# A change to a kernel

A Trainium2 kernel in raw Bass. Each change is traced through the code before it is run; then its result is given, and at the end why.

## The inputs

From the reference program:

~~~python
kernel_name = 'mk_flamingo_gated_d2_seqx_r8_6ca507'
~~~

The reference program's inputs, by name, type and shape:

~~~text
x: float32 [16, 128, 256]
ctx_2048: float32 [16, 128, 256]
mask_BxSx4224_bf0: bool [16, 128, 528]
g_xattn: float32 [2]
g_ffn: float32 [2]
L0_xattn_encoding: float32 [2, 1, 1, 256, 8]
L0_xattn_Wq: float32 [128, 128]
L0_xattn_bq: float32 [128]
L0_xattn_Wk: float32 [128, 128]
L0_xattn_bk: float32 [128]
L0_xattn_Wv: float32 [128, 128]
L0_xattn_bv: float32 [128]
L0_xattn_Wm: float32 [128, 128]
L0_xattn_bm: float32 [128]
L0_ffn_w1: float32 [1024, 256]
L0_ffn_w2: float32 [256, 1024]
L1_xattn_wq: float32 [256, 256]
L1_xattn_wk: float32 [256, 256]
L1_xattn_wv: float32 [256, 256]
L1_xattn_wo: float32 [256, 256]
L1_ffn_gate_w: float32 [8, 256]
L1_ffn_w_gate: float32 [8, 256, 176]
L1_ffn_w_up: float32 [8, 256, 176]
L1_ffn_w_down: float32 [8, 176, 256]
L1_ffn_sw_gate: float32 [256, 704]
L1_ffn_sw_up: float32 [256, 704]
L1_ffn_sw_down: float32 [704, 256]
L1_ffn_shared_gate_w: float32 [256, 1]
~~~

## The kernel

This version passes the check below. Parts that the changes do not touch are left out, as marked.

~~~python
from contextlib import ExitStack
import numpy as np
import concourse.bass as bass
from concourse import mybir
F32 = mybir.dt.float32
BF16 = mybir.dt.bfloat16
F16 = mybir.dt.float16
ALU = mybir.AluOpType
ACT = mybir.ActivationFunctionType
AX = mybir.AxisListType
P = 128
B = 16
D = 256
H, HD = 16, 8
INNER = 1024
# ... lines 16 to 21 stand in the diff
EPS = 1e-5
ROUND = 1.5 * 2.0 ** 23
NPART = 3
STACK = NPART * NPART * HD
ONES = float(np.array([0x3F803F80], np.uint32).view(np.float32)[0])
class At:
    def __init__(self, half, odd, rep=None):
        self.half, self.odd = half, odd
        self.rep = 2 * half + odd if rep is None else rep
    def plus(self, k):
        n = self.odd + k
        return At(self.half + n // 2, n % 2, self.rep + k)
    @property
    def b(self):
        return self.half * 2 + self.odd
    def count(self, per, more):
        return self.half * (2 * per) + (self.odd * per + more)
    def real(self):
        return 0 <= self.rep < B
def steps(eng, body, first, last, lead, tail, cut=None, between=None):
    for n in range(first, lead):
        body(At(n // 2, n % 2))
    marks = [lead] + [cut] * (cut is not None) + [B - tail]
    for k in range(len(marks) - 1):
        if k:
            between()
        with eng.Fori(marks[k] // 2, marks[k + 1] // 2) as half:
            body(At(half, 0, marks[k]))
            body(At(half, 1, marks[k] + 1))
    for n in range(B - tail, last):
        body(At(n // 2, n % 2))
def build(nc, a, out):
    ctx = ExitStack()
    with ctx:
# ... lines 56 to 59 left out
        class Arena:
            def __init__(self, name, words):
                self.t, self.words, self.at = sb(name, [P, words]), words, 0
            def __call__(self, shape, dt=F32, rows=P):
                n = int(np.prod(shape)) if dt is F32 else int(np.prod(shape)) // 2
                v = self.t[0:rows, self.at:self.at + n]
                self.at += n
                assert self.at <= self.words, (self.at, self.words)
# ... lines 68 to 73 left out
        first = Arena("first_arena", 15360)
        qst = first([2, H, D], BF16)
        kst = first([2, H, D], BF16)
        pT = first([8, 2 * D])
        vst = first([2, 2, H, 32])
        o_sb = first([4, D])
        first.at = 0
        wgu = first([2, 2 * HID])
        first.at = 0
        wd_hi = first([NCH, D], F16)
        wd_lo = first([NCH, D], F16)
        first.at = 2 * 2 * HID
        wd = first([NCH, D])
        wC = first([4, 2, D])
        second = Arena("second_arena", 2 * 2 * HID)
# ... lines 89 to 91 left out
        wgu_hi = second([2, 2 * HID], F16)
        wgu_lo = second([2, 2 * HID], F16)
# ... lines 94 to 111 left out
        hu = third([3, 512])
# ... lines 113 to 115 left out
        cmp_ = third([2, B * E * E])
        third.at = 9 * 512
        self_ = third([NCH * P], rows=3 * NCO)
        sel = third([NCH * P], BF16, rows=3 * NCO)
# ... lines 120 to 134 left out
        x_all = sb("x_all", [P, B, D])
# ... lines 136 to 143 left out
        tg = sb("tg", [P, 4])
        pair = [ctx.enter_context(nc.psum_tensor(f"pair{n}", [P, 1024], F32)) for n in range(3)]
        last2 = [ctx.enter_context(nc.psum_tensor(f"bank{n}", [P, 512], F32)) for n in range(6, 8)]
        bank = [pair[n // 2][:, (n % 2) * 512:(n % 2) * 512 + 512] for n in range(6)]
# ... lines 148 to 160 left out
        tb = sb("tb", [P, 8, B])
# ... lines 162 to 167 left out
        den = sb("den", [P, B])
# ... lines 169 to 179 left out
        rk = sb("rk", [P, 4, B, E])
        tri = sb("tri", [P, E * E])
        cf = sb("cf", [P, B, NCO])
# ... lines 183 to 248 left out
        s_hu = sem("up_taken")
        s_hh = sem("hidden_high_part")
        s_hl = sem("hidden_low_part")
# ... lines 252 to 256 left out
        s_cTs = sem("coefficients_turned_stored")
        s_g = sem("gate_done")
        s_u = sem("up_done")
        s_c = sem("coefficients_spread")
        s_si = sem("silu_done")
# ... lines 262 to 327 left out
        psG, psU, psC, acc = bank[4:6], bank[6:8], bank[0:2], pair[1][:, :]
        GU_PIECE, DN_PIECE = 2 * 2 * HID // 8, NCH * D // 8
        def rows_of(c):
            return min(P, HID - (c % NCH) * P)
        def slot(c):
            return c % NCH % 2
        def hu_slot(c):
            return 2 if c % NCH == NCH - 1 else c % NCH % 2
        def exists(g, c):
            return c >= 0 or not (isinstance(g, int) and g == 0)
        def wait_slot(eng, s_used, g, c):
            if exists(g, c - 2):
                eng.wait_ge(s_used, g * NCH + max(c - 1, min(c, 0)))
        class Chain:
# ... lines 342 to 347 left out
            def wait(self):
                self.eng.wait_ge(self.s, self.base + self.n)
        def apart(eng):
            eng.sem_inc(s_apart[eng.engine], 1)
        @block.sync
        def _(sp):
            def load_x(g):
                sp.dma_start(x_all[:, 4 * g:4 * g + 4, :],
                             a["x"][4 * g:4 * g + 4].rearrange("b s d -> s b d")).then_inc(s_x[g], 16)
            def load_ctx(at):
                if at.rep >= 2:
                    sp.wait_ge(s_v, at.count(1, -1))
                    apart(sp)
# ... lines 361 to 369 left out
            load_ctx(At(0, 0))
# ... lines 371 to 381 left out
            def load_stack(at, hf, half_way=lambda: None):
                if at.rep >= 2:
                    sp.wait_ge(s_st, at.count(16, -32 + 8 * hf + 8))
                    apart(sp)
                sp.wait_ge(s_qw[at.odd], at.half * 32 + 32)
                sp.wait_ge(s_kw[at.odd], at.half * 32 + 32)
                heads = slice(8 * hf, 8 * hf + 8)
# ... lines 389 to 402 left out
            def write_o(at):
                sp.wait_ge(s_oe, at.count(2, 2))
                apart(sp)
# ... lines 406 to 408 left out
            def compact(at):
                sp.wait_ge(s_ow, at.count(16, 16))
                apart(sp)
# ... lines 412 to 416 left out
            def step(at):
                last, nxt, two, three = at.plus(-1), at.plus(1), at.plus(2), at.plus(3)
                if nxt.real():
                    load_stack(nxt, 1)
                if two.real():
                    write_parts(two, 0)
                if at.real():
                    load_max(at, 1)
                if last.real():
                    write_o(last)
                if three.real():
                    load_ctx(three)
                if two.real():
                    write_parts(two, 1)
                rows = lambda: load_max(nxt, 0) if nxt.real() else None
                if two.real():
                    load_stack(two, 0, rows)
                else:
                    rows()
                if last.real():
                    compact(last)
            sp.wait_ge(s_pool0, 1)
            step(At(-1, 0))
            step(At(-1, 1))
            steps(sp, step, 0, B + 1, 4, 4)
# ... lines 442 to 444 left out
            sp.dma_start(wgu[:, :, :], a["wgu"]).then_inc(s_wD, 16)
# ... lines 446 to 458 left out
            steps(sp, load_keys, 0, B, 2, 2)
            for g in range(NG):
                sp.wait_ge(s_yD, g + 1)
                sp.dma_start(out[GROUP * g:GROUP * g + GROUP].rearrange("b s d -> s b d"),
                             x_all[:, GROUP * g:GROUP * g + GROUP, :]).then_inc(s_out, 16)
            sp.wait_ge(s_out, 16 * NG)
        @block.gpsimd
        def _(pool):
            ch = Chain(pool, s_pool0)
            ch(nc.gpsimd.memset(kst[64:96, :, :, :].bitcast(F32), ONES))
            ch.wait()
# ... lines 470 to 474 left out
            ch.wait()
            def power_of_variance(batches, after):
                pool.wait_ge(s_prep, after)
                n = batches.stop - batches.start
                nc.gpsimd.tensor_tensor(rstd[:, batches], rstd[:, batches], half_pow[:, 0:n],
                                        ALU.pow).then_inc(s_pool0, 1)
            power_of_variance(slice(0, 4), 1)
            def split(at, w, used, ready, written):
# ... lines 483 to 486 left out
                def done(ins, k):
                    ins.then_inc(s_pool, 1)
                    pool.wait_ge(s_pool, base + k)
                    if k in (1, 3):
                        apart(pool)
                r = res[:, w, :]
                done(nc.gpsimd.tensor_tensor(r, rt[:, w, 0, :], rt[:, w, 1, :], ALU.add), 1)
                done(nc.gpsimd.tensor_copy(parts[:, at.odd, w, 0, :], r), 2)
                done(nc.gpsimd.tensor_tensor(r, r, parts[:, at.odd, w, 0, :], ALU.subtract), 3)
                done(nc.gpsimd.tensor_copy(parts[:, at.odd, w, 1, :], r), 4)
                nc.gpsimd.tensor_tensor(parts[:, at.odd, w, 2, :], r, parts[:, at.odd, w, 1, :],
                                        ALU.subtract).then_inc(ready, 1)
            def divide(at):
                pool.wait_ge(s_rd, at.count(1, 1))
                if at.rep >= 1:
                    pool.wait_ge(s_wm, at.count(1, 0))
                nc.gpsimd.tensor_tensor(on[:, :], oc[:, 0, :], rden, ALU.mult)\
                  .then_inc(s_on, 1)
            def norms(batches, after):
                pool.wait_ge(s_b0, after)
                n = batches.stop - batches.start
                nc.gpsimd.tensor_tensor(rstd[:, batches], rstd[:, batches], half_pow[:, 0:n],
                                        ALU.pow)
                nc.gpsimd.tensor_tensor(tb[:, 3, batches], tb[:, 3, batches],
                                        half_pow[:, B:B + n], ALU.pow).then_inc(s_pool0, 1)
            def step(at):
                if at.plus(2).real():
                    split(at.plus(2), 1, s_ku, s_kp, s_kw)
                if at.plus(-2).real():
                    divide(at.plus(-2))
                if at.plus(3).real():
                    split(at.plus(3), 0, s_qu, s_qp, s_qw)
            split(At(0, 0), 0, s_qu, s_qp, s_qw)
# ... lines 520 to 529 stand in the diff
                nc.gpsimd.tensor_tensor(rstd[:, bass.ds(at.b, 1)], vard[:, 2 + at.odd:3 + at.odd],
                                        half_pow[:, 0:1], ALU.pow).then_inc(s_rsB, 1)
            def norm_b(at):
                pool.wait_ge(s_sq, at.count(1, 1))
                if at.rep >= 2:
                    pool.wait_ge(s_hi, at.count(1, -1))
                nc.gpsimd.tensor_tensor(nrm[:, at.odd:at.odd + 1], ssq[:, at.odd:at.odd + 1],
                                        half_pow[:, B:B + 1], ALU.pow).then_inc(s_nr, 1)
            def step_b(at):
                if at.real():
                    norm_b(at)
                if at.plus(-3).real():
                    rstd_b(at.plus(-3))
            steps(pool, step_b, 0, B + 3, 4, 4)
            pool.wait_ge(s_wS, 16)
            nc.gpsimd.tensor_copy(sel, self_).then_inc(s_sel, 1)
            def rstd_d(at):
                pool.wait_ge(s_vd, at.count(1, 1))
                if at.rep >= 2:
                    pool.wait_ge(s_xd, at.count(1, -1))
                nc.gpsimd.tensor_tensor(rstdd[:, at.odd:at.odd + 1], vard[:, at.odd:at.odd + 1],
                                        half_pow[:, 0:1], ALU.pow).then_inc(s_rsd, 1)
            steps(pool, rstd_d, 0, B, 2, 2)
        @block.scalar
        def _(act):
            act.wait_ge(s_cst, 16 * CONST_DMAS)
            nc.scalar.activation(tg[:, :], gates[:, :], ACT.Tanh).then_inc(s_act0, 1)
            def normalise(at):
                if at.rep >= 2:
                    act.wait_ge(s_q, at.count(1, -1))
                nc.scalar.activation(
                    xn[:, at.odd, :], x_all[:, bass.ds(at.b, 1), :].rearrange("p b d -> p (b d)"),
# ... lines 562 to 564 left out
            normalise(At(0, 0))
            normalise(At(0, 1))
# ... lines 567 to 603 left out
            def step(at):
                nxt, last, three = at.plus(1), at.plus(-1), at.plus(3)
                for slot in range(8):
                    if at.real():
                        exp(at, 2 * slot)
                        exp(at, 2 * slot + 1)
                    if slot == 1 and last.real():
                        store_o(last, 1)
                    if slot == 1 and at.real():
                        store_max(at, 1)
                    if slot == 3 and nxt.real():
                        store_v(nxt)
                    if slot == 2 and three.real():
                        normalise(three)
                    if slot == 5 and at.real():
                        store_o(at, 0)
                    if slot == 5 and nxt.real():
                        store_max(nxt, 0)
            step(At(-1, 1))
            act.wait_ge(s_prep, 6)
            steps(act, step, 0, B + 1, 2, 4)
# ... lines 625 to 633 left out
            def gelu(at):
# ... lines 635 to 637 left out
                nc.scalar.activation(h1[:, :], psH[at.odd], ACT.Gelu,
                                     scale=tb[:, 6, bass.ds(at.b, 1)]).then_inc(s_g1, 1)
# ... lines 640 to 667 left out
            act_b(At(-1, 0))
            act_b(At(-1, 1))
            steps(act, act_b, 0, B + 1, 4, 4)
            act.wait_ge(s_xB, B)
            flat = lambda t: t.rearrange("p a b -> p (a b)")
            def high_part(n, at, src, dst, size, scale):
                cols = bass.ds(at.count(size, -n * size), size)
                nc.scalar.activation(flat(dst)[:, cols], flat(src)[:, cols], ACT.Copy,
                                     scale=scale).then_inc(s_whi, 1)
            def act_c(at):
# ... lines 678 to 702 left out
                if 8 <= at.rep < 12:
                    high_part(8, at, wgu, wgu_hi, 2 * GU_PIECE, wsc[:, 2:3])
# ... lines 705 to 731 left out
            act_c(At(-1, 0))
            act_c(At(-1, 1))
            steps(act, act_c, 0, B + 3, 4, 4, 8, lambda: act.wait_ge(s_d0, PD_SCALES))
            act.wait_ge(s_rt, 1)
            nc.scalar.activation(rk[:, 0, :, :], rk[:, 0, :, :], ACT.Exp).then_inc(s_rta, 1)
            nc.scalar.activation(cf[:, :, E], lg[:, :, E], ACT.Exp, scale=-1.0).then_inc(s_rta, 1)
            def silu(g, c):
                n = rows_of(c)
                act.wait_ge(s_g, g * NCH + (c + 1))
                wait_slot(act, s_hu, g, c)
                nc.scalar.activation(gs[0:n, slot(c), :], psG[slot(c)][0:n, :], ACT.Silu,
                                     scale=wsc[0:n, 0:1]).then_inc(s_si, 1)
            def high_hidden(g, c):
                n = rows_of(c)
                act.wait_ge(s_hd, g * NCH + (c + 1))
                wait_slot(act, s_dn, g, c)
                nc.scalar.activation(hd_hi[0:n, slot(c), :], hu[0:n, hu_slot(c), :], ACT.Copy)\
                  .then_inc(s_hh, 1)
            def act_group(g):
                for c in range(NCH):
                    silu(g, c)
                    if not exists(g, 0 - 1) and c == 1:
                        for k in range(NG):
                            act.wait_ge(s_cT, k + 1)
                            nc.scalar.activation(cT[:, k * 512:k * 512 + 512],
                                                 bank[k].bitcast(BF16)[0:3 * NCO, 0:512], ACT.Copy)\
                              .then_inc(s_cTs, 1)
                    if exists(g, c - 1):
                        high_hidden(g, c - 1)
            act_group(0)
            with act.Fori(1, NG) as g:
                act_group(g)
            high_hidden(NG - 1, NCH - 1)
        @block.tensor
        def _(pe):
# ... lines 767 to 840 left out
            def step(at):
# ... lines 842 to 888 left out
            project_q(At(0, 0))
            pe.wait_ge(s_qu, 1)
            project_k(At(0, 0))
            pe.wait_ge(s_ku, 1)
            project_q(At(0, 1))
# ... lines 894 to 896 left out
            step(At(-1, 1))
            steps(pe, step, 0, B + 2, 4, 4)
# ... lines 899 to 945 left out
            step_b(At(-1, 0))
            step_b(At(-1, 1))
            steps(pe, step_b, 0, B + 2, 4, 4)
# ... lines 949 to 1015 left out
                    for e in range(2):
                        for c in range(2):
                            ins = nc.tensor.matmul(psO[:, e * P:e * P + P],
                                                   vc[:, at.odd, c, e * P:e * P + P],
                                                   pcT[:, c, :], start=(c == 0), stop=(c == 1))
                    ins.then_inc(s_oC, 1)
                if old.real():
                    pe.wait_ge(s_xd, old.count(1, 1))
                    if old.rep >= 1:
                        pe.wait_ge(s_lgs, old.count(1, 0))
                    for c in range(2):
                        ins = nc.tensor.transpose(psTd[:, c * P:c * P + P],
                                                  xd[:, old.odd, c * P:c * P + P], ident[:, :])
                    ins.then_inc(s_xdT, 1)
            def largest_weights():
                pe.wait_ge(s_d0, PD_COMBINED)
                pe.wait_ge(s_xdTs, 6)
                for k in range(2):
                    ins = nc.tensor.transpose(psWm[0:1, k * P:k * P + P], wmax[:, k:k + 1],
                                              ident[:, :])
                ins.then_inc(s_dP, 1)
                pe.wait_ge(s_d0, PD_ROW)
                nc.tensor.matmul(psWm[:, D:D + 2], onesf[0:1, :], wmaxr[0:1, :],
                                 start=True, stop=True).then_inc(s_dP, 1)
                pe.wait_ge(s_d0, PD_SCALES)
            step_c(At(-1, 0))
# ... lines 1042 to 1057 stand in the diff
                    ins.then_inc(done, 1)
            def spread(g, c):
                wait_slot(pe, s_hd, g, c)
                apart(pe)
                first_token, unit = (g * 512, c * P) if c >= 0 else (g * 512 - 512, (c + NCH) * P)
                nc.tensor.matmul(psC[slot(c)], sel[:, unit:unit + P],
                                 cT[:, bass.ds(first_token, 512)], start=True, stop=True)\
                  .then_inc(s_c, 1)
            def down(g, c):
                n, chunk = rows_of(c), c % NCH
                pe.wait_ge(s_hl, g * NCH + (c + 1))
                if chunk == 0 and exists(g, -1):
                    pe.wait_ge(s_yD, g)
                for t in range(GROUP):
                    tokens = slice(t * P, t * P + P)
                    for k, (h, w) in enumerate(((hd_hi, wd_hi), (hd_lo, wd_hi), (hd_hi, wd_lo))):
                        ins = nc.tensor.matmul(acc[:, t * D:t * D + D], h[0:n, slot(c), tokens],
                                               w[0:n, chunk, :],
                                               start=(chunk == 0 and t % 2 == 0 and k == 0),
                                               stop=(chunk == NCH - 1 and k == 2),
                                               skip_group_check=True)
                ins.then_inc(s_dn, 1)
            def pe_group(g):
                for c in range(NCH):
                    gate_up(g, c)
                    if not exists(g, -1) and c == 1:
                        pe.wait_ge(s_rt, RT_DONE)
                        for b in range(B):
                            ins = nc.tensor.transpose(
                                bank[b // 4].bitcast(BF16)[0:3 * NCO, (b % 4) * P:(b % 4) * P + P],
# ... lines 1088 to 1094 stand in the diff
                        down(g, c - 2)
            pe.wait_ge(s_sel, 1)
            pe.wait_ge(s_wlo, 8)
            pe.wait_ge(s_xlo, B)
            pe.wait_ge(s_lgs, B)
            pe_group(0)
            with pe.Fori(1, NG) as g:
                pe_group(g)
            spread(NG - 1, NCH - 1)
            down(NG - 1, NCH - 2)
            down(NG - 1, NCH - 1)
        @block.vector
        def _(dve):
            def statistics_of_input(b):
                if b % 4 == 0:
                    dve.wait_ge(s_x[b // 4], 16)
                nc.vector.bn_stats(bnst[:, b % 2, :], x_all[:, b, :]).then_inc(s_dve, 1)
                dve.wait_ge(s_dve, 2 * b + 1)
                nc.vector.bn_aggr(stat[:, b, :], bnst[:, b % 2, :]).then_inc(s_dve, 1)
            def add_eps(batches):
                dve.wait_ge(s_dve, 2 * batches.stop)
                nc.vector.tensor_scalar(rstd[:, batches], stat[:, batches, 1], EPS, None, ALU.add)\
                  .then_inc(s_prep, 1)
            n = 2 * B
            for b in range(4):
                statistics_of_input(b)
            add_eps(slice(0, 4))
# ... lines 1122 to 1125 left out
            nc.vector.tensor_scalar(wA[:, 5, :], wA[:, 5, :], tg[:, 0:1], None, ALU.mult)\
              .then_inc(s_prep, 1)
            dve.wait_ge(s_bm, 1)
            nc.vector.scalar_tensor_tensor(tgbm[:, :], smallA[:, 5:6], tg[:, 0:1], psM[:, 0:1],
                                           ALU.mult, ALU.add).then_inc(s_prep, 1)
# ... lines 1131 to 1133 left out
            tt, ts = nc.vector.tensor_tensor, nc.vector.tensor_scalar
            def minus_mean(batches):
                nc.vector.scalar_tensor_tensor(nmr[:, batches], stat[:, batches, 0], -1.0,
                                               rstd[:, batches], ALU.mult, ALU.mult)\
                  .then_inc(s_prep, 1)
            def rotate(at, w, made, used, ready):
# ... lines 1140 to 1142 left out
                for i in range(2):
                    ins = nc.vector.scalar_tensor_tensor(
                        rt[:, w, i, :], psM[:, i * D:i * D + D],
                        smallA[:, 2 * w + i:2 * w + i + 1], rot[:, i, :], ALU.add, ALU.mult)
                ins.then_inc(used, 1)
            def maximum(at, n):
# ... lines 1149 to 1152 left out
                nc.vector.tensor_reduce(
                    nmax[:, at.odd, hf, c, 4 * hg:4 * hg + 4],
                    psS[n % 2][:, :].rearrange("p (h m) -> p h m", h=4), AX.X, ALU.max,
# ... lines 1156 to 1166 left out
            def invert(at):
# ... lines 1168 to 1170 left out
                nc.vector.reciprocal(rden, oc[:, 1, :]).then_inc(s_rd, 1)
            def update(at):
                dve.wait_ge(s_wm, at.count(1, 1))
                xb = x_all[:, bass.ds(at.b, 1), :].rearrange("p b d -> p (b d)")
                nc.vector.scalar_tensor_tensor(xb, psM[:, 0:D], tgbm[:, 0:1], xb,
                                               ALU.add, ALU.add).then_inc(s_xA, 1)
            def statistics_1(at):
# ... lines 1178 to 1180 left out
                apart(dve)
                nc.vector.bn_stats(bnst[:, 0, :],
                                   x_all[:, bass.ds(at.b, 1), :].rearrange("p b d -> p (b d)"))\
                  .then_inc(s_bn, 1)
            def statistics_2(at):
                dve.wait_ge(s_bn, at.count(1, 1))
                apart(dve)
                nc.vector.bn_aggr(agg[:, :], bnst[:, 0, :]).then_inc(s_ag, 1)
            def statistics_3(at):
                dve.wait_ge(s_ag, at.count(1, 1))
                nc.vector.tensor_scalar(stat[:, bass.ds(at.b, 1), :].rearrange("p b d -> p (b d)"),
                                        agg[:, :], 0.0, None, ALU.add).then_inc(s_st_r, 1)
            def step(at):
                old, nxt, two, three = at.plus(-2), at.plus(1), at.plus(2), at.plus(3)
                for slot in range(8):
                    if slot == 5 and old.real():
                        statistics_1(old)
                    if nxt.real():
                        maximum(nxt, slot)
                    if slot == 0:
                        if at.real():
                            high_max(at, 1)
                        if two.real():
                            rotate(two, 1, s_k, s_ku, s_kp)
                        if at.real():
                            low_max(at, 1)
                    if slot == 1 and old.real():
                        invert(old)
                    if slot == 4:
                        if nxt.real():
                            high_max(nxt, 0)
                        if old.real():
                            update(old)
                        if nxt.real():
                            low_max(nxt, 0)
                    if slot == 5 and old.real():
                        statistics_2(old)
                    if slot == 6:
                        if old.real():
                            statistics_3(old)
                        if three.real():
                            rotate(three, 0, s_q, s_qu, s_qp)
            minus_mean(slice(0, 4))
            rotate(At(0, 0), 0, s_q, s_qu, s_qp)
            for b in range(4, 10):
                statistics_of_input(b)
            rotate(At(0, 0), 1, s_k, s_ku, s_kp)
            for b in range(10, B):
                statistics_of_input(b)
            add_eps(slice(4, B))
            rotate(At(0, 1), 0, s_q, s_qu, s_qp)
            dve.wait_ge(s_ws, 1)
            v(ts(wmean[:, :], psYB[:, 0:2], 1.0 / (INNER * D), EPS, ALU.mult, ALU.max))
            v.wait()
            v(nc.vector.reciprocal(wscale[:, :], wmean[:, :]))
            v(ts(dqw[:, :], wmean[:, 1:2], tg[:, 2:3], 1.0 / 127.0, ALU.mult, ALU.mult))
            v.wait()
            both = [(w1.rearrange("p c i -> p (c i)"), w1q.rearrange("p c i -> p (c i)")),
                    (w2.rearrange("p c i -> p (c i)"), w2q.rearrange("p c i -> p (c i)"))]
            for k, (w, wq) in enumerate(both):
                v(ts(w, w, wscale[:, k:k + 1], ROUND, ALU.mult, ALU.add))
            v.wait()
            for w, wq in both:
                v(ts(w, w, ROUND, 1.0, ALU.subtract, ALU.min))
            v.wait()
            for w, wq in both:
                v(ts(wq, w, -1.0, None, ALU.max))
# ... lines 1248 to 1265 stand in the diff
            v.wait()
            dve.wait_ge(s_pool0, 9)
            v(tt(tb[:, 0, :], tb[:, 0, :], tb[:, 1, :], ALU.max))
            v(tt(tb[:, 3, :], tb[:, 3, :], rstd[:, :], ALU.mult))
            v.wait()
            v(tt(tb[:, 2, :], tb[:, 0, :], rstd[:, :], ALU.mult))
            v(ts(tb[:, 3, :], tb[:, 3, :], 1e-12, None, ALU.max))
            v.wait()
            v(nc.vector.reciprocal(tb[:, 4, :], tb[:, 3, :]))
            v.wait()
            v(tt(tb[:, 5, :], tb[:, 2, :], tb[:, 4, :], ALU.mult))
            v(tt(tb[:, 0, :], tb[:, 4, :], rstd[:, :], ALU.mult))
            v.wait()
            v(ts(tb[:, 5, :], tb[:, 5, :], float(D) ** 0.5, EPS, ALU.mult, ALU.max))
            v.wait()
            v(nc.vector.reciprocal(tb[:, 7, :], tb[:, 5, :]))
            ts(tb[:, 6, :], tb[:, 5, :], wmean[:, 0:1], 1.0 / 127.0, ALU.mult, ALU.mult)
            v.wait()
            v(tt(tb[:, 7, :], tb[:, 7, :], tb[:, 0, :], ALU.mult))
            v.wait()
            ts(tb[:, 7, :], tb[:, 7, :], 127.0 * float(D) ** 0.5, None, ALU.mult).then_inc(s_b0, 1)
            dve.wait_ge(s_b0, PB_DONE)
            def xb(at):
                return x_all[:, bass.ds(at.b, 1), :].rearrange("p b d -> p (b d)")
            def scale_x(at):
                if at.rep >= 1:
                    dve.wait_ge(s_xi, at.count(1, 0))
                ts(xr[:, :], xb(at), stat[:, bass.ds(at.b, 1), 0], tb[:, 7, bass.ds(at.b, 1)],
                   ALU.subtract, ALU.mult).then_inc(s_xr, 1)
            def round_x(at):
# ... lines 1296 to 1298 left out
                ts(xi[:, at.odd, :], xr[:, :], ROUND, ROUND, ALU.add, ALU.subtract)\
                    .then_inc(s_xi, 1)
            def update_b(at):
                dve.wait_ge(s_yB, at.count(1, 1))
                nc.vector.scalar_tensor_tensor(xb(at), psYB[:, 0:D], tq[:, at.odd, 7:8], xb(at),
                                               ALU.mult, ALU.add).then_inc(s_xB, 1)
            def stats_1(at, updated, bn, ready):
# ... lines 1306 to 1308 left out
                apart(dve)
                nc.vector.bn_stats(bnst[:, 0, :], xb(at)).then_inc(bn, 1)
            def stats_2(at, bn):
                dve.wait_ge(bn, at.count(2, 1))
                apart(dve)
                nc.vector.bn_aggr(agg[:, :], bnst[:, 0, :]).then_inc(bn, 1)
            def stats_3(at, bn, ready):
                dve.wait_ge(bn, at.count(2, 2))
                ts(stat[:, bass.ds(at.b, 1), :].rearrange("p b d -> p (b d)"), agg[:, :], 0.0,
                   None, ALU.add).then_inc(ready, 1)
            def step_b(at):
# ... lines 1320 to 1330 left out
                scale(1, lambda: nc.vector.tensor_reduce(col(0), h2[:, at.odd, :], AX.X, ALU.max,
# ... lines 1332 to 1336 left out
                scale(2, lambda: ts(col(1), nrm[:, at.odd:at.odd + 1], 1e-12, None, ALU.max))
                if three.real():
                    scale_x(three)
                scale(3, lambda: nc.vector.reciprocal(col(2), col(1)))
                if old.real():
                    stats_1(old, s_xB, s_bnB, s_stB)
                scale(4, lambda: ts(col(3), col(0), col(2), float(INNER) ** 0.5, ALU.mult,
# ... lines 1344 to 1346 left out
                if here:
# ... lines 1348 to 1350 left out
                    ts(col(7), col(3), EPS, dqw[:, 0:1], ALU.max, ALU.mult)
                scale(5, lambda: ts(col(4), col(3), EPS, None, ALU.max))
                if old.real():
                    stats_2(old, s_bnB)
                if here:
                    dve.wait_ge(s_tq, at.count(6, 5))
                    nc.vector.reciprocal(col(5), col(4)).then_inc(s_t5, 1)
                if old.real():
# ... lines 1359 to 1361 left out
                    ts(vard[:, 2 + old.odd:3 + old.odd], agg[:, 1:2], EPS, None, ALU.add)\
# ... lines 1363 to 1365 left out
                scale(6, lambda: ts(col(6), col(5), col(2), 127.0 * float(INNER) ** 0.5,
                                    ALU.mult, ALU.mult))
                if here:
# ... lines 1369 to 1371 left out
                    ts(hr[:, at.odd, :], h2[:, at.odd, :], col(6), ROUND, ALU.mult, ALU.add)\
                        .then_inc(s_hi, 1)
            step_b(At(-2, 1))
            step_b(At(-1, 0))
            step_b(At(-1, 1))
            steps(dve, step_b, 0, B + 2, 4, 4)
            def normal_c(at):
# ... lines 1379 to 1381 left out
                ts(xc[:, at.odd, :], xb(at), stat[:, bass.ds(at.b, 1), 0],
                   rstd[:, bass.ds(at.b, 1)], ALU.subtract, ALU.mult).then_inc(s_xc, 1)
            def step_c(at):
# ... lines 1385 to 1395 left out
                if last.real():
                    dve.wait_ge(s_yC, last.count(1, 1))
                    dve.wait_ge(s_rC, last.count(1, 1))
                    nc.vector.scalar_tensor_tensor(xb(last), psYC[:, 0:D], smc[:, last.odd, 3:4],
                                                   xb(last), ALU.mult, ALU.add).then_inc(s_xC, 1)
                if at.real():
                    dve.wait_ge(s_eC, at.count(1, 1))
                    nc.vector.reciprocal(smc[:, at.odd, 2:3], smc[:, at.odd, 1:2])\
# ... lines 1404 to 1406 left out
                if at.real():
# ... lines 1408 to 1410 left out
                    ts(smc[:, at.odd, 3:4], smc[:, at.odd, 2:3], tg[:, 1:2], None, ALU.mult)\
# ... lines 1412 to 1416 left out
                if older.real():
                    dve.wait_ge(s_xdTs, older.count(1, 1))
                    cols = bass.ds(older.b * P, P)
                    tt(xT_lo[:, :, cols], xdT[:, older.odd, :, :], xT_hi[:, :, cols],
# ... lines 1421 to 1423 left out
                if nxt.real():
                    dve.wait_ge(s_sC, nxt.count(1, 1))
                    nc.vector.tensor_reduce(mxc[:, nxt.odd:nxt.odd + 1], psSc[:, 0:D], AX.X,
                                            ALU.max, negate=True).then_inc(s_c1, 1)
                if last.real():
# ... lines 1429 to 1431 left out
                    ts(vard[:, last.odd:last.odd + 1], agg[:, 1:2], EPS, None, ALU.add)\
                        .then_inc(s_vd, 1)
                if nxt.real():
# ... lines 1435 to 1437 left out
                    ts(smc[:, nxt.odd, 0:1], mxc[:, nxt.odd:nxt.odd + 1], float(D) ** -0.5, None,
                       ALU.mult).then_inc(s_mC, 1)
                if 0 <= at.rep < 8:
                    if at.rep == 0:
                        dve.wait_ge(s_wD, 48)
                    for k, w, size in ((0, wgu, GU_PIECE), (1, wd, DN_PIECE)):
                        ins = nc.vector.tensor_reduce(wmp[:, k, bass.ds(at.b, 1)],
                                                      flat(w)[:, bass.ds(at.count(size, 0), size)],
                                                      AX.X, ALU.max, apply_absolute_value=True)
                    ins.then_inc(s_wmp, 1)
                elif 8 <= at.rep < 12:
                    low_part(8, at, wgu, wgu_hi, wgu_lo, 2 * GU_PIECE, wsc[:, 2:3], 0)
                elif 12 <= at.rep < 16:
                    low_part(12, at, wd, wd_hi, wd_lo, 2 * DN_PIECE, wsc[:, 3:4], 4)
            flat = lambda t: t.rearrange("p a b -> p (a b)")
            def low_part(n, at, src, high, low, size, scale, done):
                cols = bass.ds(at.count(size, -n * size), size)
                dve.wait_ge(s_whi, at.count(1, 1 - n + done))
                nc.vector.scalar_tensor_tensor(flat(low)[:, cols], flat(src)[:, cols], scale,
                                               flat(high)[:, cols], ALU.mult, ALU.subtract)\
                  .then_inc(s_wlo, 1)
            def largest_weights():
                dve.wait_ge(s_wmp, 8)
                nc.vector.tensor_reduce(wmax[:, :], wmp[:, :, :], AX.X, ALU.max).then_inc(s_d0, 1)
                dve.wait_ge(s_dP, 1)
                nc.vector.tensor_reduce(wmaxr[:, :], psWm[0:1, 0:D]
                                        .rearrange("p (k n) -> p k n", k=2), AX.X, ALU.max)\
                  .then_inc(s_d0, 1)
                dve.wait_ge(s_dP, 2)
                ts(wsc[:, 0:2], psWm[:, D:D + 2], 1e-30, None, ALU.max).then_inc(s_d0, 1)
                dve.wait_ge(s_d0, 3)
                nc.vector.reciprocal(wsc[:, 2:4], wsc[:, 0:2]).then_inc(s_d0, 1)
                ts(wsc[:, 6:7], wsc[:, 0:1], wsc[:, 0:1], 2.0, ALU.mult, ALU.mult)\
                    .then_inc(s_d0, 1)
                dve.wait_ge(s_d0, 5)
                ts(wsc[:, 4:5], wsc[:, 2:3], 0.5, None, ALU.mult)
                ts(wsc[:, 5:6], wsc[:, 6:7], wsc[:, 1:2], None, ALU.mult).then_inc(s_d0, 1)
            def normal_d(at):
                dve.wait_ge(s_rsd, at.count(1, 1))
                if at.rep >= 2:
                    dve.wait_ge(s_xdT, at.count(1, -1))
                ts(xd[:, at.odd, :], xb(at), stat[:, bass.ds(at.b, 1), 0],
                   rstdd[:, at.odd:at.odd + 1], ALU.subtract, ALU.mult).then_inc(s_xd, 1)
            normal_c(At(0, 0))
            step_c(At(-1, 0))
            step_c(At(-1, 1))
            steps(dve, step_c, 0, B + 3, 4, 4, 8, largest_weights)
            u = Chain(dve, s_ur)
            dve.wait_ge(s_lgs, B)
            l8 = lg[:, :, 0:E]
            u(nc.vector.tensor_reduce(den[:, :], l8, AX.X, ALU.max))
            u.wait()
            wide = lambda t: t.unsqueeze(2).to_broadcast([P, B, E])
            tt(rk[:, 0, :, :], l8, wide(den[:, :]), ALU.subtract).then_inc(s_rt, 1)
            dve.wait_ge(s_rta, 2)
            other = rk[:, 0, :, :].unsqueeze(2).to_broadcast([P, B, E, E])
            own = rk[:, 0, :, :].unsqueeze(3).to_broadcast([P, B, E, E])
            cm = [cmp_[:, n, :].rearrange("p (b e j) -> p b e j", b=B, e=E) for n in range(2)]
            cf2 = [cmp_[:, n, :].rearrange("p (b k) -> p b k", b=B) for n in range(2)]
            tr = tri[:, :].unsqueeze(1).to_broadcast([P, B, E * E])
            u(tt(cm[0], other, own, ALU.is_equal))
# ... lines 1499 to 1523 stand in the diff
            u(tt(cfr[:, :, :], cf[:, :, :], cfp[:, :, 0, :], ALU.subtract))
            u.wait()
            u(nc.vector.tensor_copy(cfp[:, :, 1, :], cfr[:, :, :]))
            u.wait()
# ... lines 1528 to 1538 stand in the diff
                n, h = rows_of(c), hu[0:rows_of(c), hu_slot(c), :]
                dve.wait_ge(s_hu, g * NCH + (c + 1))
                dve.wait_ge(s_c, g * NCH + (c + 1))
                tt(h, h, psC[slot(c)][0:n, :], ALU.mult).then_inc(s_hd, 1)
                dve.wait_ge(s_hh, g * NCH + (c + 1))
                tt(hd_lo[0:n, slot(c), :], h, hd_hi[0:n, slot(c), :], ALU.subtract)\
                    .then_inc(s_hl, 1)
            def add_group(g, first_batch):
                dve.wait_ge(s_dn, g * NCH)
                xg = x_all[:, bass.ds(first_batch, GROUP), :].rearrange("p b d -> p (b d)")
                nc.vector.scalar_tensor_tensor(xg, acc, wsc[:, 5:6], xg, ALU.mult, ALU.add)\
                  .then_inc(s_yD, 1)
            def dve_group(g):
                for c in range(NCH):
                    take_up(g, c)
                    if exists(g, c - 1):
                        weigh(g, c - 1)
                    if c == 1 and exists(g, -1):
                        add_group(g, g * GROUP - GROUP)
            dve_group(0)
            with dve.Fori(1, NG) as g:
                dve_group(g)
            weigh(NG - 1, NCH - 1)
            add_group(NG, (NG - 1) * GROUP)
def host_arrays(i):
    f = lambda n: np.asarray(i[n])
    qk = np.array([d * H + hf * 8 + h for hf in range(2) for d in range(HD) for h in range(8)])
    swap = np.array([(d ^ 1) * H + hf * 8 + h for hf in range(2) for d in range(HD) for h in range(8)])
    vh = np.array([d * H + h for h in range(H) for d in range(HD)])
    mg = np.array([d * H + 4 * g + j for j in range(4) for d in range(HD) for g in range(4)])
    wq, wk, wv, wm = (f(f"L0_xattn_{n}") for n in ("Wq", "Wk", "Wv", "Wm"))
    bq, bk, bv, bm = (f(f"L0_xattn_{n}") for n in ("bq", "bk", "bv", "bm"))
    sign = np.array([1.0 if d % 2 else -1.0 for _ in range(2) for d in range(HD) for _ in range(8)],
                    np.float32)
    enc = f("L0_xattn_encoding")[:, 0, 0]
    dim = np.array([d for _ in range(2) for d in range(HD) for _ in range(8)])
# ... lines 1575 to 1582 stand in the diff
    sel = np.tile(np.arange(NCO)[:, None] == expert[None, :], (3, 1)).astype(np.float32)
    j, e = np.arange(E)[None, :], np.arange(E)[:, None]
    tri = (j < e).ravel().astype(np.float32)
    return {
        "w1": chunks(f("L0_ffn_w1").T), "w2": chunks(f("L0_ffn_w2").T),
        "wC": np.stack([chunks(f(f"L1_xattn_{n}").T) for n in ("wq", "wk", "wv", "wo")], 1),
        "ctxT": f("ctx_2048").transpose(0, 2, 1),
        "wgu": chunks(wgu), "wd": chunks(wd),
        "wr": chunks(np.concatenate([f("L1_ffn_gate_w").T, f("L1_ffn_shared_gate_w")], 1)),
        "sel": sel, "tri": tri,
        "x": f("x"), "ctx": f("ctx_2048"), "g_xattn": f("g_xattn"), "g_ffn": f("g_ffn"),
        "wA": np.stack([wq[qk].T, wq[swap].T, wk[qk].T, wk[swap].T, wv[vh].T, wm[:, mg].T], 1),
        "smallA": np.stack([bq[qk], bq[swap], bk[qk], bk[swap], sign, bm, bv[mg], pad], 1),
        "rot": np.stack([enc[0][:, dim].T, enc[1][:, dim].T], 1),
        "ident": np.eye(P, dtype=np.float32),
    }
def kernel(**inputs):
    import concourse.bacc as bacc
    from concourse.bass_utils import run_bass_kernel_spmd as run
    nc = bacc.Bacc("TRN2", target_bir_lowering=False, num_devices=1)
    arrays = {n: np.ascontiguousarray(v) for n, v in host_arrays(inputs).items()}
    a = {n: nc.dram_tensor(f"in_{n}", v.shape, mybir.dt.from_np(v.dtype), kind="ExternalInput").ap()
         for n, v in arrays.items()}
    out = nc.dram_tensor("out_x", (B, P, D), F32, kind="ExternalOutput").ap()
    build(nc, a, out)
    r = run(nc, [{f"in_{n}": v for n, v in arrays.items()}], core_ids=[0])
    return r.results[0]["out_x"]
~~~

## The check

Each version is built for the chip and then run in the instruction-level simulator with its race detector on. The run must end, and the outputs must be finite and agree with the reference within bounds. A version can fail by a data race, a semaphore race, a deadlock, NaN or inf, wrong values, a read of memory that it has not written, or a refusal by the build. The simulator fills memory that was never written with NaN and refuses most reads of bytes that still belong to an earlier tile.

## Change 1, to the kernel above

~~~diff
--- before.py
+++ after.py
@@ -16,6 +16,7 @@
 E, I, IS = 8, 176, 704
 HID = E * I + IS
 NCH = -(-HID // P)
+FULL = HID // P * P
 NCO = E + 1
 GROUP = 4
 NG = B // GROUP
@@ -520,10 +521,11 @@
             step(At(-1, 0))
             power_of_variance(slice(4, B), 5)
             step(At(-1, 1))
-            steps(pool, step, 0, B + 1, 4, 4)
-            norms(slice(0, B - 1), 1)
+            steps(pool, step, 0, B, 4, 4)
+            norms(slice(0, B - 2), 1)
+            step(At(B // 2, 0))
             step(At(B // 2, 1))
-            norms(slice(B - 1, B), 2)
+            norms(slice(B - 2, B), 2)
             def rstd_b(at):
                 pool.wait_ge(s_vB, at.count(1, 1))
                 apart(pool)
@@ -1042,16 +1044,17 @@
             step_c(At(-1, 1))
             steps(pe, step_c, 0, B + 3, 4, 4, 8, largest_weights)
             def gate_up(g, c):
-                n = rows_of(c)
-                for ps, first_col, free, done in ((psG, 0, s_si, s_g), (psU, HID, s_hu, s_u)):
+                n, last = rows_of(c), c == NCH - 1
+                assert n == (HID - FULL if last else P) and 2 * (HID - FULL) == P
+                for ps, part, free, done in ((psG, 0, s_si, s_g), (psU, 1, s_hu, s_u))[:2 - last]:
                     wait_slot(pe, free, g, c)
-                    if n < P:
-                        apart(pe)
+                    if part == 0 and (last or c == 0 and exists(g, -1)):
+                        wait_slot(pe, s_hu, g, c)
                     k = 0
                     for d in range(2):
-                        cols = slice(first_col + c * P, first_col + c * P + n)
                         for w, x in ((wgu_hi, xT_hi), (wgu_hi, xT_lo), (wgu_lo, xT_hi)):
-                            ins = nc.tensor.matmul(ps[slot(c)][0:n, :], w[:, d, cols],
+                            first = 2 * FULL if last else part * FULL + c * P
+                            ins = nc.tensor.matmul(ps[slot(c)], w[:, d, first:first + P],
                                                    x[:, d, bass.ds(g * 512, 512)],
                                                    start=(k == 0), stop=(k == 5))
                             k += 1
@@ -1088,7 +1091,8 @@
                                 cfp[:, b, :, :].rearrange("p a e -> p (a e)"), identb[:, :])
                             if b % 4 == 3:
                                 ins.then_inc(s_cT, 1)
-                        pe.wait_ge(s_cTs, NG)
+                    if not exists(g, -1) and 1 <= c <= 2:
+                        pe.wait_ge(s_cTs, (1, NG)[c - 1])
                     if exists(g, c - 1):
                         spread(g, c - 1)
                     if exists(g, c - 2):
@@ -1248,18 +1252,24 @@
             dve.wait_ge(s_pool0, 7)
             minus_mean(slice(4, B))
             step(At(-1, 1))
-            steps(dve, step, 0, B + 1, 4, 4)
+            steps(dve, step, 0, B, 4, 4)
             mean, var = stat[:, :, 0], stat[:, :, 1]
-            def spread_of_x(batches):
+            def variances(batches):
                 dve.wait_ge(s_st_r, batches.stop)
                 ts(rstd[:, batches], var[:, batches], EPS, None, ALU.add)
                 ts(tb[:, 3, batches], var[:, batches], float(D), None, ALU.mult).then_inc(s_b0, 1)
+            def extremes(batches, n, op):
                 dve.wait_ge(s_xA, batches.stop)
-                v(nc.vector.tensor_reduce(tb[:, 0, batches], x_all[:, batches, :], AX.X, ALU.max))
-                v(nc.vector.tensor_reduce(tb[:, 1, batches], x_all[:, batches, :], AX.X, ALU.min))
-            spread_of_x(slice(0, B - 1))
+                v(nc.vector.tensor_reduce(tb[:, n, batches], x_all[:, batches, :], AX.X, op))
+            early, late = slice(0, B - 2), slice(B - 2, B)
+            variances(early)
+            extremes(early, 0, ALU.max)
+            step(At(B // 2, 0))
+            extremes(early, 1, ALU.min)
             step(At(B // 2, 1))
-            spread_of_x(slice(B - 1, B))
+            variances(late)
+            extremes(late, 0, ALU.max)
+            extremes(late, 1, ALU.min)
             v.wait()
             v(tt(tb[:, 0, :], tb[:, 0, :], mean, ALU.subtract))
             v(tt(tb[:, 1, :], mean, tb[:, 1, :], ALU.subtract))
@@ -1499,25 +1509,23 @@
             u(tt(cm[1], other, own, ALU.is_gt))
             u.wait()
             u(tt(cf2[0], cf2[0], tr, ALU.mult))
+            u(ts(cf[:, :, E], cf[:, :, E], 1.0, None, ALU.add))
             u.wait()
             u(tt(cmp_[:, 0, :], cmp_[:, 0, :], cmp_[:, 1, :], ALU.add))
+            u(nc.vector.reciprocal(cf[:, :, E], cf[:, :, E]))
             u.wait()
             u(nc.vector.tensor_reduce(rk[:, 1, :, :], cm[0], AX.X, ALU.add))
+            u(ts(cf[:, :, E], cf[:, :, E], tg[:, 3:4], None, ALU.mult))
             u.wait()
-            u(ts(rk[:, 1, :, :], rk[:, 1, :, :], 2.0, None, ALU.is_lt))
-            u.wait()
-            u(tt(rk[:, 2, :, :], rk[:, 0, :, :], rk[:, 1, :, :], ALU.mult))
+            u(nc.vector.scalar_tensor_tensor(rk[:, 2, :, :], rk[:, 1, :, :], 2.0, rk[:, 0, :, :],
+                                             ALU.is_lt, ALU.mult))
             u.wait()
             u(nc.vector.tensor_reduce(den[:, :], rk[:, 2, :, :], AX.X, ALU.add))
             u.wait()
             u(nc.vector.reciprocal(den[:, :], den[:, :]))
             u.wait()
-            u(tt(cf[:, :, 0:E], rk[:, 2, :, :], wide(den[:, :]), ALU.mult))
-            u(ts(cf[:, :, E], cf[:, :, E], 1.0, None, ALU.add))
-            u.wait()
-            u(nc.vector.reciprocal(cf[:, :, E], cf[:, :, E]))
-            u.wait()
-            u(ts(cf[:, :, :], cf[:, :, :], tg[:, 3:4], None, ALU.mult))
+            u(nc.vector.scalar_tensor_tensor(cf[:, :, 0:E], rk[:, 2, :, :], tg[:, 3:4],
+                                             wide(den[:, :]), ALU.mult, ALU.mult))
             u.wait()
             u(nc.vector.tensor_copy(cfp[:, :, 0, :], cf[:, :, :]))
             u.wait()
@@ -1528,11 +1536,15 @@
             tt(cfp[:, :, 2, :], cfr[:, :, :], cfp[:, :, 1, :], ALU.subtract).then_inc(s_rt, 1)
             def take_up(g, c):
                 n = rows_of(c)
+                up = psU[slot(c)]
                 dve.wait_ge(s_si, g * NCH + (c + 1))
-                dve.wait_ge(s_u, g * NCH + (c + 1))
+                if c == NCH - 1:
+                    up = psG[slot(c)][n:2 * n, :]
+                else:
+                    dve.wait_ge(s_u, g * (NCH - 1) + (c + 1))
                 if exists(g, c - 2):
                     dve.wait_ge(s_hl, g * NCH + (c - 1))
-                nc.vector.scalar_tensor_tensor(hu[0:n, hu_slot(c), :], psU[slot(c)][0:n, :],
+                nc.vector.scalar_tensor_tensor(hu[0:n, hu_slot(c), :], up,
                                                wsc[0:n, 4:5], gs[0:n, slot(c), :],
                                                ALU.mult, ALU.mult).then_inc(s_hu, 1)
             def weigh(g, c):
@@ -1575,8 +1587,9 @@
     pad = np.zeros(P, np.float32)
     chunks = lambda w: w.reshape(-1, P, w.shape[1]).transpose(1, 0, 2)
     flat = lambda w: w.transpose(1, 0, 2).reshape(D, E * I)
-    wgu = np.concatenate([flat(f("L1_ffn_w_gate")), f("L1_ffn_sw_gate"),
-                          flat(f("L1_ffn_w_up")), f("L1_ffn_sw_up")], 1)
+    gate, up = (np.concatenate([flat(f(f"L1_ffn_w_{n}")), f(f"L1_ffn_sw_{n}")], 1)
+                for n in ("gate", "up"))
+    wgu = np.concatenate([gate[:, :FULL], up[:, :FULL], gate[:, FULL:], up[:, FULL:]], 1)
     wd = np.zeros((NCH * P, D), np.float32)
     wd[:HID] = np.concatenate([f("L1_ffn_w_down").reshape(E * I, D), f("L1_ffn_sw_down")], 0)
     expert = np.minimum(np.arange(NCH * P) // I, E)
~~~

### Trace

1. The hunks, in order.
   - `FULL = HID // P * P`.
   - Pool: `steps` ends at B instead of B + 1, `norms` splits at B − 2, and step 16 is explicit (`rstd`, `tb`, `s_b0`, `s_pool0`).
   - PE `gate_up`: the last chunk becomes one matmul group in `psG`. The column layout changes, a wait on `s_hu` is added and `apart` goes.
   - PE `s_cTs`: wait for 1 at c = 1, for NG at c = 2.
   - DVE: `variances` and `extremes` replace `spread_of_x`, around steps 16 and 17.
   - DVE router: `cf`, `rk`, `den` reordered and fused on chain `u`.
   - DVE `take_up`: reads `psG` rows 64:128 for the last chunk; `s_u` counts 16 per group.
   - Host: `wgu` columns reordered.

2. Constants. HID = 8·176 + 704 = 2112, NCH = 17, FULL = 2048, HID − FULL = 64, so the assert `2 * (HID - FULL) == P` holds. NCO = 9, NG = 4.

3. Pool and DVE phase end. `steps(…, 0, B, 4, 4)` runs 0..3, a loop 4..11, then 12..15. At step r DVE does `statistics_*` and `update` for batch r − 2, so after step 15 batches 0..13 are finished: 14 batches, equal to `early.stop`. The wait `s_st_r` ≥ 14 is met by work already issued, as is `s_xA` ≥ 14. Step 16 handles batch 14, step 17 batch 15, then the `late` waits ask for 16.

4. Can Pool's `norms(early, 1)` block before `divide(14)`? It needs `s_b0` ≥ 1, which DVE raises right after step 15. DVE step 15 needs `update(13)`, hence `s_wm` 14, hence `divide(13)`, which Pool issued in its own step 15. `invert(14)` belongs to DVE step 16, so `divide(14)` is wanted only afterwards. No cycle. `norms(late, 2)` waits for the second `s_b0` increment; two `norms` still give two `s_pool0` increments, so the wait for 9 and `PB_DONE` keep their totals.

5. Do accesses overlap now that the early block runs one step sooner? `variances(early)` overwrites `rstd[:, 0:14]`. The ACT reader `normalise` for batch 15 is in ACT step 12, and DVE's `rotate` of batch 15 in its step 12 follows the projection of that data. All reads are therefore earlier. `update(14)` writes `x_all[14]` while `extremes(early, 1, …)` reads 0..13, and `statistics_3(14)` writes `stat[14]`: disjoint. Pool's powers on 0..13 and DVE's `variances(late)` on 14..15 are disjoint. The closing `v.wait()` covers all four reductions before `tb[:, 0]` is read.

6. Host layout against `gate_up`. Columns are gate 0:2048, up 2048:4096, gate tail 4096:4160, up tail 4160:4224. For c = 3, gate starts at 384 and up at 2432. For c = 16 `first` = 4096, ending at 4224 = 2·HID. Output partitions 0:64 hold gate and 64:128 up, both in bank 4 (`psG[0]`). The weight maximum and scale see the same set of numbers.

7. Semaphore counts. `[:2 - last]` leaves one part at c = 16, so `s_g` gains 17 per group and `s_u` 16. `take_up` waits for `g * (NCH - 1) + (c + 1)`: group 1, c = 0 asks for 17, group 3, c = 15 for 64. Both match. At c = 16 DVE waits for `s_si` ≥ 17g + 17, and `silu` itself waited for `s_g`, so the matmuls have finished and ACT has left bank 4 before DVE reads it.

8. Can PE overwrite the up tail before DVE reads it? The next writer of `psG[0]` is chunk 0 of the next group. Its `s_si` wait alone covers only ACT. The added line `wait_slot(pe, s_hu, g, c)` at c = 0 gives max(−1, min(0, 0)) = 0, so `s_hu` ≥ 17g, meaning all seventeen `take_up` of the previous group. With g = 0 `exists(g, -1)` is false and no earlier tail exists. That closes the race.

9. Could that wait hang? `take_up(g−1, 16)` needs `s_hl` up to `weigh` of chunk 14, whose `spread` PE issued at c = 15; `silu(16)` needs only c = 16 matmuls. All precede on PE. At c = 16 the wait asks for `take_up(14)`, which needs `weigh(12)`, whose `spread` ran at c = 13. Both resolve.

10. Operand legality in `take_up`. `up` is PSUM partitions 64:128; `gs` and the scalar `wsc` are SBUF partitions 0:64. The Trainium skill on the Vector engine limits differing start partitions for SBUF inputs, and here both SBUF inputs start at 0. The skill's PSUM page permits one tensor input from PSUM. Output is `hu[0:64, 2]`, shape [64, 512] throughout. How `last2` enters `bank` is left out, so whether `psU[slot(c)]` is already an access pattern is not printed; `bank[0:6]` elements are, and other unsliced uses such as `psC[slot(c)]` fit.

11. The removed `apart(pe)` only increments a counter that no printed line waits on; the data wait before it stays.

12. `s_cTs` at 1. At c = 1 `spread(0, 0)` reads `cT[:, 0:512]` and writes bank 0. ACT's copy k = 0 is both the writer of those columns and the reader of bank 0, so the first increment suffices. Copies k = 1..3 read banks 1..3 concurrently, which differ from bank 0. At c = 2 NG is awaited before `spread(0, 1)` (bank 1) and `down(0, 0)` (banks 2, 3). One engine makes all increments in order.

13. Router arithmetic. The `cf[:, :, E]` sequence is +1, reciprocal, times `tg[:, 3:4]`, with a `u.wait()` between each. The fused `(rk1 < 2.0) * rk0` equals the earlier pair. `(rk2 * tg) * wide(den)` applies the gate once to columns 0:8, and E already has it. The first read of `cf` for `cfp` follows another `u.wait()`. Only rounding order differs.

14. Forecast: the riskiest new access is DVE's read of `psG[0]` rows 64:128, ordered by `s_si` before it and by the added `s_hu` wait at chunk 0 after it. No open fault remains in the printed lines, so the version should pass; residual doubt is the form of `bank[6:8]`.

Verdict before the run: it passes the check (chance of passing: 87 in 100).

### Result

The version passed the check.

## Why change 1 passed

A near version failed with a data race:

~~~text
PsumBankConflict: PSUM bank conflict (core 0): DVE READ(pair2) and the earlier PE WRITE(pair2) both use PSUM bank 4, partitions 64-95, and nothing orders them: the earlier instruction is PE instruction #2896 and engine DVE is only synchronized with PE instructions through #2882.
Prior Instruction I-5734 :  PE Matmult out=[dt.float32@pair2_set:[[1024, 128], [1, 512]]] in=[dt.float16@fourth_arena_set:R[PE_tmp_5732][[11264, 128], [1, 512]], dt.float16@second_arena_set:[[16896, 128], [1, 128]]] start_tensor_calc=True stop_tensor_calc=False tile_size=(128, 128) tile_position=(0, 0) 
[cut]
~~~

From that version to this one:

~~~diff
--- before.py
+++ after.py
@@ -1049,5 +1049,5 @@
                 for ps, part, free, done in ((psG, 0, s_si, s_g), (psU, 1, s_hu, s_u))[:2 - last]:
                     wait_slot(pe, free, g, c)
-                    if last:
+                    if part == 0 and (last or c == 0 and exists(g, -1)):
                         wait_slot(pe, s_hu, g, c)
                     k = 0
~~~

The change puts both tails of chunk 16 into `psG[0]`, which is bank 4: gate in partitions 0:64, up in 64:128. In the earlier kernel only ACT's `silu` read that bank here, so the `s_si` wait freed it. Now DVE also reads it, through `up = psG[slot(c)][n:2 * n, :]`, and `s_si` says nothing about that read.

The next writer is chunk 0 of the following group. The condition `c == 0 and exists(g, -1)` makes PE wait for `s_hu` ≥ 17g before its first matmul into `psG[0]`, so all seventeen `take_up` calls of the previous group have finished.

The near version had `if last:` and lacked that case. Its `s_hu` wait at chunk 0 stood only before the `psU` part, six matmuls too late. The message reports bank 4, partitions 64-95, a DVE read against a PE write with a register-held moving operand and `start_tensor_calc=True`. The likely pair is the tail `take_up` and the first gate matmul of the next group. Thirteen matmuls lie between the tail's last matmul and that write (one `spread`, twelve in `down`), which fits #2882 and #2896 if only matmuls count.

The rule is from the message and the Trainium skill's PSUM page: two engines on one bank and quadrant need an order.

The trace in hindsight. The forecast was right. Step 8 decided it: it found that `s_si` covers only ACT and that the added `s_hu` wait covers DVE's read, with the threshold 17g; step 14 named the same access as the riskiest. Step 9 is wrong in one detail: it says that `silu(16)` needs only c = 16 matmuls, but `wait_slot(act, s_hu, g, c)` also makes it wait for `take_up(14)`. PE's own wait before those matmuls asks for the same `take_up`, so the conclusion that nothing hangs stands. Step 5 rests partly on left-out lines, since the rest of `normalise` and the waits in `rotate` are not printed. Step 10 leaves open the form of `psU[slot(c)]`; the pass settles that the builder and simulator accept it, and nothing about the chip.

To carry over. When a second engine begins to read part of a PSUM bank, check that the bank's next writer waits for that reader before its first write, including across the wrap to the next loop group, and not only for the reader it already waited on.
